# A change to a kernel

A Trainium2 kernel in raw Bass. Each change is traced through the code before it is run; then its result is given, and at the end why.

## The inputs

From the reference program:

~~~python
kernel_name = 'mk_sandwich_d2_jaxref_r8_55eb37'
~~~

The reference program's inputs, by name, type and shape:

~~~text
L0_attn_x: float32 [2, 1024, 256]
L0_attn_wq: float32 [256, 256]
L0_attn_wk: float32 [256, 64]
L0_attn_wv: float32 [256, 64]
L0_attn_wo: float32 [256, 256]
L0_ffn_W_fc: float32 [1024, 256]
L0_ffn_W_proj: float32 [256, 1024]
L1_attn_W_in: float32 [256, 1216]
L1_attn_W_out: float32 [512, 256]
L1_attn_dt_bias: float32 [64]
L1_attn_A_log: float32 [64]
L1_attn_D_param: float32 [64]
L1_attn_B_bias: float32 [64, 64]
L1_attn_C_bias: float32 [64, 64]
L1_attn_rope_freqs: float32 [64, 32]
L1_attn_norm_w: float32 [512]
L1_ffn_factors: float32 [8, 256, 256]
L1_ffn_bias: float32 [256]
~~~

## The kernel

This version passes the check below. Parts that the changes do not touch are left out, as marked.

~~~python
from contextlib import ExitStack
import numpy as np
import concourse.bass as bass
from concourse import mybir
F32 = mybir.dt.float32
BF16 = mybir.dt.bfloat16
I32 = mybir.dt.int32
ALU = mybir.AluOpType
ACT = mybir.ActivationFunctionType
AX = mybir.AxisListType.X
P = 128
BLOCKS = 4
ARENA = 39168
C = 256
KC = C // P
EPS_LN = 1e-5
H0, G0, D0, WIN = 16, 4, 16, 32
HPG = H0 // G0
SPLIT = 6 * D0
NEG = -1e30
QX_BANKS = ((0, 1, 2), (3, 6, 7))
MAX_BANKS = (0, 1, 5)
EPS_FF = float(np.finfo(np.float32).eps)
HID, GROUP = 1024, 64
HK = HID // P
HEADS, HD, NS = 64, 8, 64
DI = HEADS * HD
ROT = NS // 2
EPS_SS = 1e-6
Q = 64
PAIRS = HEADS // 2
ROUND = 1.5 * 2.0 ** 23
RANK = 8
def attention_plan(NT):
    def pieces(i):
        n = i + 1
        if n <= 4:
            nh = 4 // n
            return [(h, nh, 0, n) for h in range(0, H0, nh)]
        nh = 4 // (n - 4)
        return [p for h in range(0, H0, nh) for p in [(q, 1, 0, 4) for q in range(h, h + nh)] + [(h, nh, 4, n - 4)]]
# ... lines 42 to 69 left out
    def __init__(self, region):
        self.region, self.used = region, 0
    def take(self, *shape, dt=F32, parts=P):
        n = int(np.prod(shape))
        words = n if dt == F32 else (n + 1) // 2
        flat = self.region[0:parts, self.used:self.used + words]
        self.used += words
        if dt != F32:
            flat = flat.bitcast(dt)
        assert self.used <= self.region.shape[1], self.used
        if len(shape) == 1:
            return flat
        names = "abcdef"[:len(shape)]
        return flat.rearrange(f"p ({' '.join(names)}) -> p {' '.join(names)}", **dict(zip(names, shape)))
def build(nc, x, wq, wk, wv, wo, w_fc, w_proj, w_in, w_out, dt_bias, a_log, d_param, b_bias, c_bias, freqs, norm_w,
          factors, bias, ident_d, cos_d, sin_d, masks_d, reset_d, pick_d, spread_d, steps_d, heads_d, out):
    NB, T, _ = x.shape
    NT = T // P
# ... lines 88 to 91 left out
    with ctx:
        def sb(name, shape, dt=F32):
            return ctx.enter_context(nc.sbuf_tensor(name, shape, dt))
        def sem(name):
            return ctx.enter_context(nc.semaphore(name))
        PS = ctx.enter_context(nc.psum_tensor("PS", [P, 8, 512], F32))
        def psb(bank, n=1):
            return PS[:, bank, :].bitcast(BF16)
# ... lines 100 to 113 left out
        dpar = sb("dpar", [P, HEADS])
# ... lines 115 to 118 left out
        X = sb("X", [P, NT, C])
        S = sb("S", [P, NT, C])
        XN = S
        XT = sb("XT", [P, KC, T])
# ... lines 123 to 134 left out
        arena = Arena(region)
        def sb(name, shape, dt=F32):
            return arena.take(*shape[1:], dt=dt, parts=shape[0])
        QT = sb("QT", [SPLIT + 3, H0, T], BF16)
        KT = sb("KT", [SPLIT + 3, G0, T], BF16)
        V = sb("V", [P, NT, G0, 32])
        VW = sb("VW", [P, NT, G0, 32])
        QK = sb("QK", [P, 2, 20, D0])
        RA = sb("RA", [P, 20, D0])
        RB = sb("RB", [P, 20, D0])
# ... lines 145 to 147 left out
        QX = sb("QX", [P, 2, 20, 6, D0], BF16)
        MB = sb("MB", [P, H0, 2])
        NM = sb("NM", [P, H0])
        NR = sb("NR", [P, H0])
        MX = sb("MX", [P, 3, H0], BF16)
        MS = sb("MS", [3 * H0, P], BF16)
        ML = sb("ML", [P, H0])
        PL = sb("PL", [P, H0 * WIN])
        PLE = sb("PLE", [P, H0 * WIN])
        PLT = sb("PLT", [P, H0 * WIN])
        PB = sb("PB", [P, 2 * G0, 512])
        OG = sb("OG", [P, 512])
        OL2 = sb("OL2", [P, 2, 512])
        RG = sb("RG", [P, 2, H0])
        AG = sb("AG", [P, C])
        AL = sb("AL", [P, C])
        AG2 = sb("AG2", [P, C])
        ATT = sb("ATT", [P, KC, P])
        attention_used = arena.used
        arena = Arena(region)
        hT = arena.take(HK, T)
        HQ = arena.take(HK, 512)
        RL = arena.take(2, 512)
        YF = arena.take(KC, 512)
        w1T = arena.take(KC, HID)
        w2T = arena.take(HK, C)
        w1T_d = nc.dram_tensor("w1T_scratch", (P, KC * HID), F32, kind="Internal").ap()
        w2T_d = nc.dram_tensor("w2T_scratch", (P, HK * C), F32, kind="Internal").ap()
        arena = Arena(region)
        fac = arena.take(KC, RANK, C)
        onesc = sbl("onesc", [P, 1])
# ... lines 179 to 181 left out
        TW = arena.take(2, 2048)
        TWB = arena.take(2, 2048, dt=BF16)
        TR = arena.take(2, 2048, dt=BF16)
        TA = arena.take(2, 2048)
        TG = arena.take(2, 32)
        TGB = arena.take(2, 32, dt=BF16)
        TH = arena.take(2, 2, 32)
# ... lines 189 to 191 left out
        FR = arena.take(2, ROT, parts=PAIRS)
        FP = arena.take(3, 2, ROT, dt=BF16, parts=PAIRS)
        alog = arena.take(1)
        masks_f = arena.take(2 * P + H0 * WIN)
        arena.used = max(arena.used, attention_used)
        TWT = arena.take(2, 2048)
        steps_f = TWT[0:112, 0, 0:T]
        heads_f = TWT[:, 1, 0:4 * P]
        FE = arena.take(3, 8, P, dt=BF16, parts=PAIRS)
        ones_b = arena.take(T, dt=BF16)
        setup_used = arena.used
        arena = Arena(region)
        XS = arena.take(NT, DI)
        XV = arena.take(4, T)
        DT8 = arena.take(NT, HEADS)
        DTW = arena.take(NT, HEADS)
        ELT = arena.take(NT, HEADS)
        CD = arena.take(PAIRS, T // Q)
        MV = arena.take(PAIRS // 4, T, dt=BF16)
        shared = arena.used
        BCD = arena.take(NT, 3 * NS)
        BSQ = arena.take(NT, 2 * NS)
        DTA = arena.take(NT, HEADS)
        DTE = arena.take(NT, HEADS)
        WT = arena.take(NT, HEADS)
        BD = arena.take(NT, 4, P)
        DT = arena.take(NT, 2, HEADS)
        CUM = arena.take(T)
        LH = arena.take(T)
        LRES = arena.take(T)
        LP = arena.take(3, T, dt=BF16)
        ELH = arena.take(T)
        WH = arena.take(T)
        LCH = arena.take(PAIRS, T // Q)
        RST = arena.take(T)
        prep_used = arena.used
        arena.used = shared
        ZB = arena.take(T)
# ... lines 230 to 235 left out
        BT = arena.take(2, NT, P)
        DD = arena.take(2, T)
        SS = arena.take(2, 16, 16)
        YT = arena.take(NT, 4, HD)
        YC = arena.take(2, 512)
        MT = S[:].rearrange("p t c -> p (t c)").rearrange("p (r t) -> p r t", r=2)
        arena.used = max(arena.used, setup_used, prep_used)
        DEC = arena.take(2, 16, 16)
        UI = arena.take(4, 2, 2, HD, NT)
        US = arena.take(2, NT, 2, 2, HD, 2)
        NL = arena.take(HEADS, Q, dt=BF16)
        steps = arena.take(T, dt=BF16)
        FZ = arena.take(PAIRS, P, dt=BF16)
        heads = arena.take(4, P, dt=BF16)
        arena.used = shared
        SZ = arena.take(2, DI)
        GT = arena.take(2, DI // P, P)
        GQ = arena.take(DI)
        parts_d = nc.dram_tensor("parts_scratch", (P, 4, T), BF16, kind="Internal").ap()
        turns_d = nc.dram_tensor("turns_scratch", (PAIRS, 3, 8, P), BF16, kind="Internal").ap()
        s_w = sem("weights_loaded")
        s_wt = sem("ff_weights_staged")
        s_wb = sem("bf16_identity_ready")
# ... lines 259 to 323 left out
        s_dt = sem("dt_ready")
        s_dtt = sem("dt_transposed")
        s_dtc = sem("dt_t_ready")
        s_rst = sem("reset_loaded")
        s_lh = sem("decays_ready")
        s_lp = sem("parts_ready")
        s_lc = sem("chunk_decays_masked")
        s_eh = sem("decay_exps_ready")
        s_tk = sem("decays_transposed")
        s_tkc = sem("decays_by_token_ready")
# ... lines 334 to 340 left out
        s_nl = sem("decay_weights_loaded")
        s_mv0 = sem("first_rows_loaded")
        s_mv = sem("rows_loaded")
        s_prep = sem("token_factors_ready")
# ... lines 345 to 355 left out
        s_u = sem("inputs_ready")
        s_zc = sem("chunk_sums_ready")
# ... lines 358 to 362 left out
        s_yt = sem("pair_out_t_ready")
# ... lines 364 to 374 left out
        NLOAD = 22
        NCONST = 2
        LAST = PAIRS // 4 - 1
        def at(b, n, back=0):
            return b * PAIRS + (max(n - back, -1) + 1 if isinstance(n, int) else n - back + 1)
        @block.sync
        def _(sp):
# ... lines 382 to 410 left out
            for k in range(4):
                for q in range(3):
                    r = 32 * q + 8 * k
                    sp.dma_start(FZ[r:r + 8].rearrange("r (i k) c -> r k i c", k=4)[:, k], rates[k, q]).then_inc(s_fz, 16)
            sp.dma_start(parts_d[:, 3, :], ones_b).then_inc(s_fz, 16)
            with sp.Fori(0, NB) as b:
                sp.wait_ge(s_out, b * 16)
                sp.dma_start(X[:], x[bass.ds(b, 1), :, :].rearrange("o (t p) c -> p (o t) c", p=P)).then_inc(s_x, 16)
                for i in range(NT):
                    sp.wait_ge(s_ms, b * NT + i + 1)
# ... lines 421 to 427 left out
                sp.wait_ge(s_s, b * BLOCKS * NT + 2 * NT)
                sp.dma_start(RST, reset_d).then_inc(s_rst, 16)
                sp.wait_ge(s_lp, b + 1)
                sp.dma_start(parts_d[:, 0:3, :], LP).then_inc(s_lps, 16)
                sp.wait_ge(s_lps, (b + 1) * 16)
                sp.wait_ge(s_fz, 13 * 16)
                cum = parts_d[0:HEADS].rearrange("(i q) a t -> (q a) i t", q=8)
                low = parts_d[HEADS:].rearrange("(i q) a t -> (q a) i t", q=8)
                for lo, hi, done in ((0, 1, s_mv0), (1, PAIRS // 4, s_mv)):
                    for q in range(3):
                        sp.dma_start(MV[32 * q:32 * q + 32, lo:hi], cum[:, lo:hi]).then_inc(done, 16)
                    sp.dma_start(MV[96:128, lo:hi], low[:, lo:hi]).then_inc(done, 16)
                    if lo == 0:
                        for a in range(3):
                            sp.dma_start(NL[64 + 16 * a:80 + 16 * a], parts_d[HEADS:, a].rearrange("h (k s) -> k h s", s=Q)
                                         ).then_inc(s_nl, 16)
                def swap(n, k):
                    sp.wait_ge(s_t1, at(b, n))
                    for q in range(4):
                        sp.dma_start(T2[32 * q:32 * q + 32, k % 2, :],
                                     T1[32 * (q ^ 1):32 * (q ^ 1) + 32, k % 2, :]).then_inc(s_t2[k % 2], 16)
                swap(0, 0)
                swap(1, 1)
                def slots(it, last):
                    for k in range(4):
                        if not (last and k >= 2):
                            swap(it * 4 + k + 2, k)
# ... lines 455 to 458 left out
                sp.wait_ge(s_res, b + 1)
                sp.dma_start(out[bass.ds(b, 1), :, :].rearrange("o (t p) c -> p (o t) c", p=P), X[:]).then_inc(s_out, 16)
            sp.wait_ge(s_out, 16 * NB)
        @block.gpsimd
        def _(pool):
# ... lines 464 to 504 left out
            with pool.Fori(0, NB) as b:
# ... lines 506 to 532 left out
                        nc.gpsimd.tensor_tensor(HQ[:, 0], HQ[:, 0], HQ[:, k], ALU.add)
                        pool.drain()
                    pool.drain().then_inc(s_hs, 1)
                def slots(it):
                    for k in range(4):
                        n, r = it * 4 + k, k % 2
                        pool.wait_ge(s_pm, at(b, n))
                        nc.gpsimd.tensor_tensor(PB1[:, r], PB1[:, r], PB2, ALU.add).then_inc(s_bb, 1)
                        nc.gpsimd.tensor_tensor(PC1[:, r], PC1[:, r], PC2, ALU.add).then_inc(s_bc, 1)
                slots(0)
                with pool.Fori(1, LAST) as it:
# ... lines 544 to 546 left out
        def _(act):
            def transposed_input(b, block):
                for i in range(NT):
                    act.wait_ge(s_xtp, b * BLOCKS * NT + block * NT + i + 1)
                    nc.scalar.copy(XT[:, :, i * P:(i + 1) * P],
                                   PS[:, 6 + i % 2, 0:KC * P].rearrange("p (k t) -> p k t", k=KC)).then_inc(s_xt, 1)
            act.wait_ge(s_w, 16 * NLOAD)
            nc.scalar.copy(identb[:], ident[:])
            nc.scalar.copy(masks[:], masks_f).then_inc(s_wb, 1)
            nc.scalar.activation(rate[64:128], alog[64:128], ACT.Exp)
            act.drain()
            nc.scalar.mul(rate[64:128], rate[64:128], -1.0).then_inc(s_na, 1)
            act.wait_ge(s_ex, 2)
            nc.scalar.copy(rows[:], PS[:, 4, 0:4 * PAIRS].rearrange("p (k r) -> p k r", k=4)).then_inc(s_rp, 1)
            for u in range(8):
                act.wait_ge(s_wtp, u + 1)
                nc.scalar.copy(TWT[:, u // 4, (u % 4) * 512:(u % 4 + 1) * 512], PS[:, u % 4, :]).then_inc(s_wtc, 1)
            act.wait_ge(s_wtc, 8)
            act.dma_start(w1T_d, TWT[:, 0]).then_inc(s_wts, 16)
# ... lines 566 to 570 left out
            with act.Fori(0, NB) as b:
# ... lines 572 to 633 left out
                for half in range(2):
# ... lines 635 to 645 left out
                    for c in range(KC):
                        act.wait_ge(s_yf, b * 4 + half * 2 + c + 1)
                        act.wait_ge(s_y, b * 4 + half * 2)
                        nc.scalar.copy(YF[:, c], PS[:, 5 + c, :]).then_inc(s_yfc, 1)
                    for j in range(2):
                        act.wait_ge(s_y, b * 4 + half * 2 + j + 1)
                        i = half * 4 + 2 * j
                        nc.scalar.copy(S[:, i:i + 2, :].rearrange("p t c -> p (t c)"), PS[:, (7, 5)[j], :]).then_inc(s_s, 2)
                transposed_input(b, 2)
                for i in range(NT):
                    act.wait_ge(s_in, b * NT + i + 1)
                    nc.scalar.copy(XS[:, i, :], PS[:, i % 2, :])
                    nc.scalar.copy(BCD[:, i, :], PS[:, 2 + i % 2, 0:3 * NS]).then_inc(s_inc, 1)
                act.wait_ge(s_ab, b + 1)
                nc.scalar.activation(DTE, DTA, ACT.Abs)
                act.drain()
                nc.scalar.activation(DTE, DTE, ACT.Exp, scale=-1.0)
                act.drain()
                nc.scalar.activation(DTE, DTE, ACT.Ln, bias=1.0).then_inc(s_lg, 1)
                act.wait_ge(s_lh, b + 1)
                nc.scalar.activation(ELH[64:128], LH[64:128], ACT.Exp)
                nc.scalar.activation(WH[64:128], WH[64:128], ACT.Exp).then_inc(s_eh, 1)
                act.wait_ge(s_tk, b + 1)
                nc.scalar.copy(ELT, PS[:, 1, :].rearrange("p (t h) -> p t h", t=NT))
                nc.scalar.activation(CD, PS[:, 3, :].rearrange("p (r k) -> p r k", r=PAIRS), ACT.Exp)
                nc.scalar.copy(WT, PS[:, 2, :].rearrange("p (t h) -> p t h", t=NT)).then_inc(s_tkc, 1)
                for i in range(NT):
                    act.wait_ge(s_bdt, b * NT + i + 1)
                    nc.scalar.copy(XV[:, :, i * P:(i + 1) * P],
                                   PS[:, 6 + i % 2, :].rearrange("p (k t) -> p k t", k=4)).then_inc(s_xv, 1)
                def whole_turns(n, k):
                    act.wait_ge(s_zm, at(b, n))
                    act.wait_ge(s_pm, at(b, n, 2))
                    nc.scalar.activation(T1[:, k % 2], PS[:, 0:2, :].rearrange("p k t -> p (k t)"), ACT.Identity,
                                         bias=roundc[:], scale=1.0).then_inc(s_tr, 1)
                def sines(n, k):
                    act.wait_ge(s_zw, at(b, n))
                    nc.scalar.activation(T1[:, k % 2], ZB, ACT.Sin, scale=-6.283185).then_inc(s_t1, 1)
                def spread_decays(n, k):
                    act.wait_ge(s_ss, at(b, n, 2))
                    nc.scalar.copy(DEC[:, k % 2, :, 1:16],
                                   CD[:, bass.ds(n, 1), 0:15].to_broadcast([P, 16, 15])).then_inc(s_d0, 1)
                def turn_copy(n, k, half):
                    act.wait_ge(s_tb, at(b, n, 1) * 2 + 1 + half)
                    act.wait_ge(s_zc, at(b, n, 2))
                    nc.scalar.copy(BT[:, k % 2, 4 * half:4 * half + 4].rearrange("p t n -> p (t n)"),
                                   PS[:, 4, :]).then_inc(s_btc, 1)
                def decays(n, k):
                    act.wait_ge(s_dp, at(b, n))
                    act.wait_ge(s_mt, at(b, n, 2))
                    nc.scalar.activation(DD[:, k % 2], PS[:, 0:2, :].rearrange("p k t -> p (k t)"),
                                         ACT.Exp).then_inc(s_de, 1)
                def out_copy(n, k):
                    act.wait_ge(s_yt, at(b, n))
                    act.wait_ge(s_yi, at(b, n, 2))
                    nc.scalar.copy(YC[:, k % 2], PS[:, 6, :]).then_inc(s_yc, 1)
                def slots(it, first, last):
                    for k in range(4):
                        n = it * 4 + k
                        spread_decays(n, k)
                        if not (last and k >= 2):
                            whole_turns(n + 2, k)
                        turn_copy(n, k, 0)
                        if not (last and k >= 2):
                            sines(n + 2, k)
                        if not (first and k == 0):
                            out_copy(n - 1, k + 3)
                        decays(n, k)
                        turn_copy(n, k, 1)
                for k in range(2):
                    whole_turns(k, k)
                    sines(k, k)
                slots(0, True, False)
                with act.Fori(1, LAST) as it:
                    slots(it, False, False)
                slots(LAST, False, True)
                out_copy(PAIRS - 1, 1)
                for i in range(NT + 2):
# ... lines 724 to 727 left out
                    if 0 < i <= NT:
                        n = i - 1
                        act.drain()
                        act.wait_ge(s_gg, b * NT + n + 1)
                        nc.scalar.activation(GQ, XS[:, n, :], ACT.Square, accum_out=gs[:, n:n + 1]).then_inc(s_sq, 1)
                        act.wait_ge(s_gt, b * NT + n + 1)
                        act.wait_ge(s_so, b * NT + max(n - 1, 0))
                        nc.scalar.copy(GT[:, n % 2], PS[:, 2 + n % 2, :].rearrange("p (k t) -> p k t", k=4)).then_inc(s_gtc, 1)
                    if i > 1:
                        n = i - 2
                        act.wait_ge(s_so, b * NT + n + 1)
                        nc.scalar.copy(S[:, n, :], PS[:, 4 + n % 2, 0:C]).then_inc(s_s, 1)
                transposed_input(b, 3)
        @block.vector
        def _(dve):
            def moments(src, arrived=None):
                for i in range(NT):
                    if arrived is not None:
                        dve.wait_ge(s_s, arrived + i + 1)
                    nc.vector.bn_stats(bst[:, i, :], src[:, i, :])
                dve.drain()
                for i in range(NT):
                    nc.vector.bn_aggr(mv[:, i, :], bst[:, i, :])
                dve.drain()
            def root(dst, width=NT):
                w = slice(0, width)
                nc.vector.tensor_scalar(seed[:, w], var[:, w].bitcast(I32), 1, None, ALU.logical_shift_right)
                nc.vector.tensor_scalar(nwt[:, 1, w], var[:, w], -0.5, None, ALU.mult)
                dve.drain()
                nc.vector.tensor_scalar(rs0[:, w].bitcast(I32), seed[:, w], -1, 0x5F3759DF, ALU.mult, ALU.add)
                dve.drain()
                for step in range(3):
                    nc.vector.tensor_tensor(nwt[:, 0, w], rs0[:, w], rs0[:, w], ALU.mult)
                    dve.drain()
                    nc.vector.tensor_tensor(nwt[:, 0, w], nwt[:, 0, w], nwt[:, 1, w], ALU.mult)
                    dve.drain()
                    nc.vector.scalar_tensor_tensor(dst[:, w] if step == 2 else rs0[:, w], nwt[:, 0, w], 1.5,
                                                   rs0[:, w], ALU.add, ALU.mult)
                    dve.drain()
            def norm_input():
                moments(X)
                nc.vector.tensor_scalar(var[:, 0:NT], mv[:, :, 1], EPS_LN, None, ALU.add)
                dve.drain()
                root(rstd)
                for i in range(NT):
                    nc.vector.tensor_scalar(XN[:, i, :], X[:, i, :], mv[:, i, 0:1], rstd[:, i:i + 1], ALU.subtract,
                                            ALU.mult).then_inc(s_xn, 1)
# ... lines 775 to 831 left out
            with dve.Fori(0, NB) as b:
# ... lines 833 to 926 left out
                dve.drain()
                nc.vector.tensor_scalar(var[:, 0:2 * NT], var[:, 0:2 * NT], 1.0 / NS, EPS_SS, ALU.mult, ALU.add)
                dve.wait_ge(s_lg, b + 1)
                nc.vector.scalar_tensor_tensor(DT[:, :, 0], DTA, 0.0, DTE, ALU.max, ALU.add)
                nc.vector.scalar_tensor_tensor(DT[:, :, 1], DTA, 0.0, DTE, ALU.max, ALU.add).then_inc(s_dt, 1)
                dve.drain()
                root(rstd, 2 * NT)
                nc.vector.tensor_scalar(DT8, DT[:, :, 0], float(NS) ** -0.5, None, ALU.mult)
                dve.wait_ge(s_dtt, b + 1)
                dve.wait_ge(s_rst, (b + 1) * 16)
                nc.vector.tensor_tensor_scan(CUM, RST, PS[:, 4:6, :].rearrange("p k t -> p (k t)"), 0.0, ALU.mult, ALU.add)
                dve.drain()
                nc.vector.tensor_scalar(LH, CUM, rate[:], None, ALU.mult)
                dve.drain()
                lh = LH[64:128].rearrange("h (k s) -> h k s", s=Q)
                nc.vector.tensor_tensor(WH[64:128].rearrange("h (k s) -> h k s", s=Q),
                                        lh[:, :, Q - 1:Q].to_broadcast([HEADS, T // Q, Q]), lh, ALU.subtract).then_inc(s_lh, 1)
                nc.vector.tensor_copy(LP[:, 0], LH)
                nc.vector.memset(PS[:, 5, :], 0.0)
                dve.drain()
# ... lines 947 to 952 left out
                dve.drain()
                nc.vector.tensor_tensor(LP[:, 2], LRES, LP[:, 1], ALU.subtract).then_inc(s_lp, 1)
                for i in range(NT):
                    for w in range(2):
# ... lines 957 to 963 left out
                        last = nc.vector.tensor_scalar(o[:, :, 1, :], vb, sc, None, ALU.mult)
                    last.then_inc(s_bd, 1)
                dve.wait_ge(s_tkc, b + 1)
                nc.vector.tensor_tensor(DTW, DT8, WT, ALU.mult).then_inc(s_prep, 1)
                def reduce_turns(n, k):
                    dve.wait_ge(s_tr, at(b, n))
                    dve.wait_ge(s_t1, at(b, n, 1))
                    nc.vector.scalar_tensor_tensor(ZB, T1[:, k % 2], ROUND, PS[:, 0:2, :].rearrange("p k t -> p (k t)"),
                                                   ALU.subtract, ALU.subtract).then_inc(s_zw, 1)
                def products(n, k):
                    dve.wait_ge(s_t2[k % 2], b * PAIRS * 32 + (n - k % 2) * 32 + 64)
                    dve.wait_ge(s_g, at(b, n, 2))
                    dve.wait_ge(s_bc, at(b, n, 1))
                    dve.wait_ge(s_yt, at(b, n, 2))
                    g = lambda j: rows[:, j, bass.ds(n, 1)]
                    nc.vector.scalar_tensor_tensor(PB1[:, k % 2], XV[:, 0], g(0), T1[:, k % 2], ALU.add, ALU.mult)
                    nc.vector.scalar_tensor_tensor(PB2, XV[:, 1], g(1), T2[:, k % 2], ALU.add, ALU.mult)
                    nc.vector.scalar_tensor_tensor(PC1[:, k % 2], XV[:, 2], g(2), T1[:, k % 2], ALU.add, ALU.mult)
                    nc.vector.scalar_tensor_tensor(PC2, XV[:, 3], g(3), T2[:, k % 2], ALU.add, ALU.mult).then_inc(s_pm, 1)
                def inputs(n, k):
                    dve.wait_ge(s_zc, at(b, n, 3))
                    dve.wait_ge(s_yt, at(b, n, 3))
                    m = k // 2 % 2
                    x = XS[:, :, bass.ds(n * 16, 32)]
                    each = x.rearrange("p t (r h d) -> p t r h d", r=2, h=2)
                    all4 = x.rearrange("p t (e d) -> p t e d", d=HD)
                    for c in range(2):
                        for h in range(2):
                            q, t = slice(64 * c, 64 * c + 64), slice(64 * h, 64 * h + 64)
                            f = DT8[q, :, bass.ds(n * 2, 4)].rearrange("p t (r h) -> p t r h", h=2)[:, :, :, h]
                            nc.vector.tensor_tensor(UI[t, 2 * m:2 * m + 2, c, h].rearrange("p r d t -> p t r d"),
                                                    each[q, :, :, h], f.unsqueeze(3).to_broadcast([64, NT, 2, HD]), ALU.mult)
                    for c in range(2):
                        q = slice(64 * c, 64 * c + 64)
                        nc.vector.tensor_tensor(US[q, m, :, :, :, :, c].rearrange("p t r h d -> p t (r h) d"), all4[q],
                                                DTW[q, :, bass.ds(n * 2, 4)].unsqueeze(3).to_broadcast([64, NT, 4, HD]), ALU.mult)
                    dve.drain()
                    d = dpar[:, bass.ds(n * 2, 4)].unsqueeze(1).unsqueeze(3).to_broadcast([P, NT, 4, HD])
                    nc.vector.tensor_tensor(all4, all4, d, ALU.mult).then_inc(s_u, 2)
                def mixing(n, k):
                    dve.wait_ge(s_g, at(b, n))
                    dve.wait_ge(s_de, at(b, n))
                    dve.wait_ge(s_yt, at(b, n, 2))
                    nc.vector.tensor_tensor(MT[:, k % 2].rearrange("p (k t) -> p k t", k=2), PS[:, 2:4, :],
                                            DD[:, k % 2].rearrange("p (k t) -> p k t", k=2), ALU.mult).then_inc(s_mt, 1)
                    dve.wait_ge(s_zc, at(b, n))
                    dve.wait_ge(s_d0, at(b, n))
                    nc.vector.tensor_tensor_scan(SS[:, k % 2].rearrange("p e k -> p (e k)"),
                                                 DEC[:, k % 2].rearrange("p e k -> p (e k)"),
                                                 PS[:, 5, 15:271], 0.0, ALU.mult, ALU.add).then_inc(s_ss, 1)
                def pair_outputs(n):
                    dve.wait_ge(s_yi, at(b, n + 1))
                    e = ELT[:, :, bass.ds(n * 2, 4)].unsqueeze(3).to_broadcast([P, NT, 4, HD])
                    y = PS[:, 7, :].rearrange("p (y t e d) -> p y t e d", y=2, t=NT, d=HD)
                    nc.vector.tensor_tensor(YT, y[:, 0], e, ALU.mult)
                    dve.drain()
                    nc.vector.tensor_tensor(YT, YT, y[:, 1], ALU.add)
                    dve.drain()
                    own = XS[:, :, bass.ds(n * 16, 32)].rearrange("p t (e d) -> p t e d", d=HD)
                    nc.vector.tensor_tensor(own, own, YT, ALU.add).then_inc(s_yd, 2)
                def slots(it, first, last):
                    for k in range(4):
                        n = it * 4 + k
                        products(n, k)
                        if not (first and k == 0):
                            mixing(n - 1, k + 3)
                        if not (last and k >= 2):
                            reduce_turns(n + 2, k)
                        if k % 2 == 1 and not (first and k == 1):
                            pair_outputs(n - 3)
                        if k % 2 == 1 and not (last and k == 3):
                            inputs(n + 1, k + 1)
                reduce_turns(0, 0)
                reduce_turns(1, 1)
                inputs(0, 0)
                slots(0, True, False)
                with dve.Fori(1, LAST) as it:
                    slots(it, False, False)
# ... lines 1042 to 1044 left out
                for i in range(NT):
                    dve.wait_ge(s_sz, b * NT + i + 1)
                    nc.vector.tensor_tensor(XS[:, i, :], XS[:, i, :], SZ[:, i % 2], ALU.mult).then_inc(s_gg, 1)
                dve.wait_ge(s_sq, (b + 1) * NT)
                nc.vector.tensor_scalar(var[:, 0:NT], gs[:], 1.0 / DI, EPS_SS, ALU.mult, ALU.add)
# ... lines 1050 to 1070 left out
        def _(pe):
# ... lines 1072 to 1092 left out
            def transpose_input(b, block):
                for i in range(NT):
                    pe.wait_ge(s_xn, b * BLOCKS * NT + block * NT + i + 1)
                    pe.wait_ge(s_xt, b * BLOCKS * NT + block * NT + max(i - 1, 0))
                    for k in range(KC):
                        last = tr(PS[:, 6 + i % 2, k * P:(k + 1) * P], XN[:, i, k * P:(k + 1) * P], ident[:])
                    last.then_inc(s_xtp, 1)
                pe.wait_ge(s_xt, b * BLOCKS * NT + (block + 1) * NT)
            pe.wait_ge(s_rp, 1)
            pe.wait_ge(s_wtc, 8)
            with pe.Fori(0, NB) as b:
# ... lines 1104 to 1133 left out
                def out_products(n):
                    i, j = units[n * G0][1:3]
                    if j == 0:
                        pe.wait_ge(s_og, b * NT + i)
                    for g in range(G0):
                        v = n * G0 + g
                        pe.wait_ge(s_p, b * nunits + v + 1)
                        mm(PS[32 * g:32 * g + 32, 4, :], V[:, j, g, :], PB[:, v % (2 * G0), :], start=j == 0, stop=j == i,
                           tile_position=(0, 32 * g), skip_group_check=True).then_inc(s_pv, 1)
# ... lines 1143 to 1288 left out
                def phases(it, k):
                    n = it * 4 + k
                    pe.wait_ge(s_de, at(b, n, 3))
                    for half in range(2):
                        last = mm(PS[:, half, :], flat(FZ[0:96, bass.ds(n, 1), :]),
                                  flat(MV[0:96, bass.ds(it, 1), half * 512:(half + 1) * 512]), start=True, stop=True)
                    last.then_inc(s_zm, 1)
                def decay_args(it, k, ahead):
                    n = it * 4 + k
                    if ahead:
                        pe.wait_ge(s_zw, at(b, n + 2))
                    pe.wait_ge(s_de, at(b, n, 1))
                    for half in range(2):
                        t = slice(half * 512, (half + 1) * 512)
                        mm(PS[:, half, :], NL[0:112, bass.ds(n * 2, 2), :].rearrange("r h s -> r (h s)"), steps[0:112, t],
                           start=True, stop=False)
                        last = mm(PS[:, half, :], heads[:, k, :], flat(MV[:, bass.ds(it, 1), t]), start=False, stop=True)
                    last.then_inc(s_dp, 1)
                def turn(n, k, half):
                    r = k % 2
                    if half == 0:
                        pe.wait_ge(s_bb, at(b, n))
                    pe.wait_ge(s_btc, at(b, n, 1) * 2 + half)
                    for i in range(4 * half, 4 * half + 4):
                        last = tr(PS[:, 4, (i % 4) * P:(i % 4 + 1) * P], PB1[:, r, i * P:(i + 1) * P], ident[:])
                    last.then_inc(s_tb, 1)
                def gram(n, k, half):
                    r = k % 2
                    if half == 0:
                        pe.wait_ge(s_w, 16 * NLOAD)
                        pe.wait_ge(s_bc, at(b, n))
                        pe.wait_ge(s_mt, at(b, n, 1))
                    for i in range(4 * half, 4 * half + 4):
                        for h in range(2):
                            for c in range(2):
                                t = slice(i * P + 64 * c, i * P + 64 * c + 64)
                                q = slice(64 * h, 64 * h + 64)
                                last = mm(PS[q, 2 + half, (i % 4) * P + 64 * c:(i % 4) * P + 64 * c + 64],
                                          PB1[q, r, t], PC1[q, r, t], start=True, stop=True, tile_position=(64 * h, 64 * h))
                    if half == 1:
                        last.then_inc(s_g, 1)
                def chunk_sums(n, k):
                    pe.wait_ge(s_btc, at(b, n) * 2)
                    pe.wait_ge(s_u, at(b, n))
                    pe.wait_ge(s_ss, at(b, n, 1))
                    m, r = k // 2 % 2, k % 2
                    for i in range(NT):
                        for h in range(2):
                            w = 2 if i < NT - 1 else 1
                            to = PS[64 * h:64 * h + 64, 5, 16:272].rearrange("p (e k) -> p e k", k=16)
                            last = mm(to[:, 8 * h:8 * h + 8, 2 * i:2 * i + w], BT[:, r, i, 64 * h:64 * h + 64],
                                      US[:, m, i, r, h, :, 0:w], start=True, stop=True, tile_position=(0, 64 * h))
                    last.then_inc(s_zc, 1)
                def outputs(n, k):
                    r, slot = k % 2, k % 4
                    pe.wait_ge(s_ss, at(b, n))
                    pe.wait_ge(s_u, at(b, n))
                    pe.wait_ge(s_yc, at(b, n, 1))
                    states = SS[:, r].rearrange("p e k -> p (e k)").rearrange("p (j k) -> p k j", k=8)
                    each = PC1[:, r].rearrange("p (c k t) -> p k c t", c=2, k=8)
                    for i in range(NT):
                        g, o = i // 2, i % 2 * P
                        mm(PS[32 * g:32 * g + 32, 6, o:o + P].rearrange("p (c t) -> p c t", c=2), states[:, i], each[:, i],
                           start=True, stop=True, tile_position=(0, 32 * g))
                    each = MT[:, r].rearrange("p (c k t) -> p k c t", c=2, k=8)
                    for i in range(NT):
                        g, o = i // 2, i % 2 * P
                        own = UI[:, slot, i % 2].rearrange("p h d t -> p (h d t)").rearrange("p (j t) -> p t j", t=4)
                        last = mm(PS[32 * g:32 * g + 32, 6, 256 + o:256 + o + P].rearrange("p (c t) -> p c t", c=2),
                                  own[:, g], each[:, i], start=True, stop=True, tile_position=(0, 32 * g))
                    last.then_inc(s_yt, 1)
                def turn_outputs(n, k):
                    r = k % 2
# ... lines 1362 to 1372 left out
                def slots(it, first, last_):
                    for k in range(4):
                        n = it * 4 + k
                        turn(n, k, 0)
                        if not (first and k == 0):
                            outputs(n - 1, k + 3)
                        decay_args(it, k, not (last_ and k >= 2))
                        gram(n, k, 0)
                        turn(n, k, 1)
                        gram(n, k, 1)
                        if first and k == 0:
                            pe.wait_ge(s_mv, (b + 1) * 4 * 16)
                        if k == 0:
                            phases(it, 3)
                        elif not last_:
                            phases(it + 1, k - 1)
                        chunk_sums(n, k)
                        if not (first and k == 0):
                            turn_outputs(n - 1, k + 3)
# ... lines 1392 to 1395 left out
                for k in range(3):
                    if k:
                        pe.wait_ge(s_zw, b * PAIRS + k)
                    phases(0, k)
                pe.wait_ge(s_nl, (b + 1) * 3 * 16)
                slots(0, True, False)
                with pe.Fori(1, LAST) as it:
# ... lines 1403 to 1434 left out
def constants(T):
    t = np.arange(T, dtype=np.float32)
    inv_freq = (1.0 / 10000.0 ** (np.arange(0, D0, 2, dtype=np.float32) / D0)).astype(np.float32)
    angles = t[:, None] * np.concatenate([inv_freq, inv_freq])[None, :]
    cos, sin = np.cos(angles).astype(np.float32), np.sin(angles).astype(np.float32)
    sin[:, 0:D0 // 2] *= -1
    by_tile = lambda a: np.ascontiguousarray(a.reshape(T // P, P, D0).transpose(1, 0, 2))
    r = np.arange(P)
    masks = np.concatenate([
        np.where(r[None, :] > r[:, None], NEG, 0.0),
        np.where(r[:, None] > r[None, :], NEG, 0.0),
        np.tile(np.where(np.arange(WIN)[None, :] > (r % WIN)[:, None], NEG, 0.0), (1, H0)),
    ], axis=1).astype(np.float32)
    return dict(
        ident=np.eye(P, dtype=np.float32), cos=by_tile(cos), sin=by_tile(sin), masks=masks,
        reset=np.where((r < HEADS)[:, None], 1.0, np.arange(T)[None, :] % Q != 0).astype(np.float32),
        pick=(r[:, None, None] == 32 * (r[None, None, 0:64] // 16) + 2 * (r[None, None, 0:64] % 16) + r[None, 0:2, None]
              ).astype(np.float32),
        spread=np.concatenate([r[0:HEADS, None] // 2 == r[None, 0:PAIRS], r[0:HEADS, None] % 2 == r[None, :] // 64],
                              axis=1).astype(np.float32),
        steps=np.concatenate([
            np.where(r[0:64, None] > np.arange(T)[None, :] % Q, NEG, 0.0),
            np.where(r[0:48, None] % 16 == np.arange(T)[None, :] // Q, -1.0, 0.0),
        ], axis=0).astype(np.float32),
        heads=np.stack([(r[:, None] >= 96) & ((r[:, None] - 96) // 8 == k) & (r[:, None] % 4 < 3)
                        & (r[:, None] % 8 // 4 == r[None, :] // 64) for k in range(4)], axis=1
                       ).reshape(P, 4 * P).astype(np.float32))
_INS = ["L0_attn_x", "L0_attn_wq", "L0_attn_wk", "L0_attn_wv", "L0_attn_wo", "L0_ffn_W_fc", "L0_ffn_W_proj",
        "L1_attn_W_in", "L1_attn_W_out", "L1_attn_dt_bias", "L1_attn_A_log", "L1_attn_D_param", "L1_attn_B_bias",
        "L1_attn_C_bias", "L1_attn_rope_freqs", "L1_attn_norm_w", "L1_ffn_factors", "L1_ffn_bias"]
_CONSTANTS = ["ident", "cos", "sin", "masks", "reset", "pick", "spread", "steps", "heads"]
def kernel(**inputs):
    import numpy as _np
    import concourse.bacc as _bacc
    from concourse import mybir as _mybir
    from concourse.bass_utils import run_bass_kernel_spmd as _run
    nc = _bacc.Bacc("TRN2", target_bir_lowering=False, num_devices=1)
    made = constants(inputs["L0_attn_x"].shape[1])
    arrays, args = {}, []
    for name in _INS + _CONSTANTS:
        a = _np.ascontiguousarray(inputs[name] if name in _INS else made[name])
        arrays[f"in_{name}_dram"] = a
        args.append(nc.dram_tensor(f"in_{name}_dram", a.shape, _mybir.dt.from_np(a.dtype), kind="ExternalInput").ap())
    shape = inputs["L0_attn_x"].shape
    args.append(nc.dram_tensor("out_0_dram", shape, _mybir.dt.float32, kind="ExternalOutput").ap())
# ... lines 1480 to 1483 left out
~~~

## The check

Each version is built for the chip and then run in the instruction-level simulator with its race detector on. The run must end, and the outputs must be finite and agree with the reference within bounds. A version can fail by a data race, a semaphore race, a deadlock, NaN or inf, wrong values, a read of memory that it has not written, or a refusal by the build. The simulator fills memory that was never written with NaN and refuses most reads of bytes that still belong to an earlier tile.

## Change 1, to the kernel above

~~~diff
--- before.py
+++ after.py
@@ -10,7 +10,7 @@
 AX = mybir.AxisListType.X
 P = 128
 BLOCKS = 4
-ARENA = 39168
+ARENA = 41984
 C = 256
 KC = C // P
 EPS_LN = 1e-5
@@ -203,8 +203,7 @@
         arena = Arena(region)
         XS = arena.take(NT, DI)
         XV = arena.take(4, T)
-        DT8 = arena.take(NT, HEADS)
-        DTW = arena.take(NT, HEADS)
+        XW = arena.take(NT, DI)
         ELT = arena.take(NT, HEADS)
         CD = arena.take(PAIRS, T // Q)
         MV = arena.take(PAIRS // 4, T, dt=BF16)
@@ -218,12 +217,14 @@
         DT = arena.take(NT, 2, HEADS)
         CUM = arena.take(T)
         LH = arena.take(T)
-        LRES = arena.take(T)
+        LRES = BSQ.rearrange("p t n -> p (t n)")
         LP = arena.take(3, T, dt=BF16)
         ELH = arena.take(T)
         WH = arena.take(T)
         LCH = arena.take(PAIRS, T // Q)
-        RST = arena.take(T)
+        LQ = arena.take(3, T, dt=BF16)
+        RST = LQ.rearrange("p q t -> p (q t)").bitcast(F32)[:, 0:T]
+        LN, LS = WH, CUM
         prep_used = arena.used
         arena.used = shared
         ZB = arena.take(T)
@@ -252,6 +253,7 @@
         GT = arena.take(2, DI // P, P)
         GQ = arena.take(DI)
         parts_d = nc.dram_tensor("parts_scratch", (P, 4, T), BF16, kind="Internal").ap()
+        sources_d = nc.dram_tensor("sources_scratch", (HEADS, 3, T), BF16, kind="Internal").ap()
         turns_d = nc.dram_tensor("turns_scratch", (PAIRS, 3, 8, P), BF16, kind="Internal").ap()
         s_w = sem("weights_loaded")
         s_wt = sem("ff_weights_staged")
@@ -327,6 +329,9 @@
         s_rst = sem("reset_loaded")
         s_lh = sem("decays_ready")
         s_lp = sem("parts_ready")
+        s_ln = sem("log_steps_ready")
+        s_lq = sem("source_parts_ready")
+        s_lqs = sem("source_parts_stored")
         s_lc = sem("chunk_decays_masked")
         s_eh = sem("decay_exps_ready")
         s_tk = sem("decays_transposed")
@@ -437,10 +442,12 @@
                     for q in range(3):
                         sp.dma_start(MV[32 * q:32 * q + 32, lo:hi], cum[:, lo:hi]).then_inc(done, 16)
                     sp.dma_start(MV[96:128, lo:hi], low[:, lo:hi]).then_inc(done, 16)
-                    if lo == 0:
-                        for a in range(3):
-                            sp.dma_start(NL[64 + 16 * a:80 + 16 * a], parts_d[HEADS:, a].rearrange("h (k s) -> k h s", s=Q)
-                                         ).then_inc(s_nl, 16)
+                sp.wait_ge(s_lq, b + 1)
+                sp.dma_start(sources_d, LQ[64:128]).then_inc(s_lqs, 16)
+                sp.wait_ge(s_lqs, (b + 1) * 16)
+                for a in range(3):
+                    sp.dma_start(NL[64 + 16 * a:80 + 16 * a], sources_d[:, a].rearrange("h (k s) -> k h s", s=Q)
+                                 ).then_inc(s_nl, 16)
                 def swap(n, k):
                     sp.wait_ge(s_t1, at(b, n))
                     for q in range(4):
@@ -533,6 +540,14 @@
                         nc.gpsimd.tensor_tensor(HQ[:, 0], HQ[:, 0], HQ[:, k], ALU.add)
                         pool.drain()
                     pool.drain().then_inc(s_hs, 1)
+                pool.wait_ge(s_lh, b + 1)
+                nc.gpsimd.tensor_tensor(LQ[64:128, 0], LS[64:128], onesc[64:128].to_broadcast([HEADS, T]), ALU.mult)
+                pool.drain()
+                nc.gpsimd.tensor_tensor(LS[64:128], LS[64:128], LQ[64:128, 0], ALU.subtract)
+                pool.drain()
+                nc.gpsimd.tensor_copy(LQ[64:128, 1], LS[64:128])
+                pool.drain()
+                nc.gpsimd.tensor_tensor(LQ[64:128, 2], LS[64:128], LQ[64:128, 1], ALU.subtract).then_inc(s_lq, 1)
                 def slots(it):
                     for k in range(4):
                         n, r = it * 4 + k, k % 2
@@ -662,6 +677,9 @@
                 nc.scalar.activation(DTE, DTE, ACT.Exp, scale=-1.0)
                 act.drain()
                 nc.scalar.activation(DTE, DTE, ACT.Ln, bias=1.0).then_inc(s_lg, 1)
+                act.wait_ge(s_dtt, b + 1)
+                nc.scalar.activation(LN[64:128], PS[64:128, 4:6, :].rearrange("p k t -> p (k t)"), ACT.Ln,
+                                     scale=float(NS) ** -0.5).then_inc(s_ln, 1)
                 act.wait_ge(s_lh, b + 1)
                 nc.scalar.activation(ELH[64:128], LH[64:128], ACT.Exp)
                 nc.scalar.activation(WH[64:128], WH[64:128], ACT.Exp).then_inc(s_eh, 1)
@@ -699,6 +717,21 @@
                     act.wait_ge(s_yt, at(b, n))
                     act.wait_ge(s_yi, at(b, n, 2))
                     nc.scalar.copy(YC[:, k % 2], PS[:, 6, :]).then_inc(s_yc, 1)
+                def inputs(n, k):
+                    act.wait_ge(s_zc, at(b, n, 3))
+                    act.wait_ge(s_yt, at(b, n, 3))
+                    m = k // 2 % 2
+                    x = XS[:, :, bass.ds(n * 16, 32)].rearrange("p t (r h d) -> p t r h d", r=2, h=2)
+                    for c in range(2):
+                        for h in range(2):
+                            q, t = slice(64 * c, 64 * c + 64), slice(64 * h, 64 * h + 64)
+                            for r in range(2):
+                                nc.scalar.copy(UI[t, 2 * m + r, c, h].rearrange("p d t -> p t d"), x[q, :, r, h])
+                    w = XW[:, :, bass.ds(n * 16, 32)].rearrange("p t (e d) -> p t e d", d=HD)
+                    for c in range(2):
+                        q = slice(64 * c, 64 * c + 64)
+                        last = nc.scalar.copy(US[q, m, :, :, :, :, c].rearrange("p t r h d -> p t (r h) d"), w[q])
+                    last.then_inc(s_u, 2)
                 def slots(it, first, last):
                     for k in range(4):
                         n = it * 4 + k
@@ -712,9 +745,13 @@
                             out_copy(n - 1, k + 3)
                         decays(n, k)
                         turn_copy(n, k, 1)
+                        if k % 2 == 1 and not (last and k == 3):
+                            inputs(n + 1, k + 1)
                 for k in range(2):
                     whole_turns(k, k)
                     sines(k, k)
+                act.wait_ge(s_prep, b + 1)
+                inputs(0, 0)
                 slots(0, True, False)
                 with act.Fori(1, LAST) as it:
                     slots(it, False, False)
@@ -927,20 +964,22 @@
                 dve.drain()
                 nc.vector.tensor_scalar(var[:, 0:2 * NT], var[:, 0:2 * NT], 1.0 / NS, EPS_SS, ALU.mult, ALU.add)
                 dve.wait_ge(s_lg, b + 1)
-                nc.vector.scalar_tensor_tensor(DT[:, :, 0], DTA, 0.0, DTE, ALU.max, ALU.add)
-                nc.vector.scalar_tensor_tensor(DT[:, :, 1], DTA, 0.0, DTE, ALU.max, ALU.add).then_inc(s_dt, 1)
+                nc.vector.scalar_tensor_tensor(DT[:, :, 0], DTA, 1e-30, DTE, ALU.max, ALU.add)
+                nc.vector.scalar_tensor_tensor(DT[:, :, 1], DTA, 1e-30, DTE, ALU.max, ALU.add).then_inc(s_dt, 1)
                 dve.drain()
                 root(rstd, 2 * NT)
-                nc.vector.tensor_scalar(DT8, DT[:, :, 0], float(NS) ** -0.5, None, ALU.mult)
                 dve.wait_ge(s_dtt, b + 1)
                 dve.wait_ge(s_rst, (b + 1) * 16)
                 nc.vector.tensor_tensor_scan(CUM, RST, PS[:, 4:6, :].rearrange("p k t -> p (k t)"), 0.0, ALU.mult, ALU.add)
                 dve.drain()
                 nc.vector.tensor_scalar(LH, CUM, rate[:], None, ALU.mult)
                 dve.drain()
-                lh = LH[64:128].rearrange("h (k s) -> h k s", s=Q)
+                lh, ls = (a[64:128].rearrange("h (k s) -> h k s", s=Q) for a in (LH, LS))
+                dve.wait_ge(s_ln, b + 1)
+                nc.vector.tensor_tensor(LS[64:128], LH[64:128], LN[64:128], ALU.subtract)
+                dve.drain()
                 nc.vector.tensor_tensor(WH[64:128].rearrange("h (k s) -> h k s", s=Q),
-                                        lh[:, :, Q - 1:Q].to_broadcast([HEADS, T // Q, Q]), lh, ALU.subtract).then_inc(s_lh, 1)
+                                        lh[:, :, Q - 1:Q].to_broadcast([HEADS, T // Q, Q]), ls, ALU.subtract).then_inc(s_lh, 1)
                 nc.vector.tensor_copy(LP[:, 0], LH)
                 nc.vector.memset(PS[:, 5, :], 0.0)
                 dve.drain()
@@ -964,7 +1003,9 @@
                         last = nc.vector.tensor_scalar(o[:, :, 1, :], vb, sc, None, ALU.mult)
                     last.then_inc(s_bd, 1)
                 dve.wait_ge(s_tkc, b + 1)
-                nc.vector.tensor_tensor(DTW, DT8, WT, ALU.mult).then_inc(s_prep, 1)
+                nc.vector.tensor_tensor(XW.rearrange("p t (h d) -> p (t h) d", d=HD), XS.rearrange("p t (h d) -> p (t h) d", d=HD),
+                                        WT.rearrange("p t h -> p (t h)").unsqueeze(2).to_broadcast([P, NT * HEADS, HD]),
+                                        ALU.mult).then_inc(s_prep, 1)
                 def reduce_turns(n, k):
                     dve.wait_ge(s_tr, at(b, n))
                     dve.wait_ge(s_t1, at(b, n, 1))
@@ -980,26 +1021,6 @@
                     nc.vector.scalar_tensor_tensor(PB2, XV[:, 1], g(1), T2[:, k % 2], ALU.add, ALU.mult)
                     nc.vector.scalar_tensor_tensor(PC1[:, k % 2], XV[:, 2], g(2), T1[:, k % 2], ALU.add, ALU.mult)
                     nc.vector.scalar_tensor_tensor(PC2, XV[:, 3], g(3), T2[:, k % 2], ALU.add, ALU.mult).then_inc(s_pm, 1)
-                def inputs(n, k):
-                    dve.wait_ge(s_zc, at(b, n, 3))
-                    dve.wait_ge(s_yt, at(b, n, 3))
-                    m = k // 2 % 2
-                    x = XS[:, :, bass.ds(n * 16, 32)]
-                    each = x.rearrange("p t (r h d) -> p t r h d", r=2, h=2)
-                    all4 = x.rearrange("p t (e d) -> p t e d", d=HD)
-                    for c in range(2):
-                        for h in range(2):
-                            q, t = slice(64 * c, 64 * c + 64), slice(64 * h, 64 * h + 64)
-                            f = DT8[q, :, bass.ds(n * 2, 4)].rearrange("p t (r h) -> p t r h", h=2)[:, :, :, h]
-                            nc.vector.tensor_tensor(UI[t, 2 * m:2 * m + 2, c, h].rearrange("p r d t -> p t r d"),
-                                                    each[q, :, :, h], f.unsqueeze(3).to_broadcast([64, NT, 2, HD]), ALU.mult)
-                    for c in range(2):
-                        q = slice(64 * c, 64 * c + 64)
-                        nc.vector.tensor_tensor(US[q, m, :, :, :, :, c].rearrange("p t r h d -> p t (r h) d"), all4[q],
-                                                DTW[q, :, bass.ds(n * 2, 4)].unsqueeze(3).to_broadcast([64, NT, 4, HD]), ALU.mult)
-                    dve.drain()
-                    d = dpar[:, bass.ds(n * 2, 4)].unsqueeze(1).unsqueeze(3).to_broadcast([P, NT, 4, HD])
-                    nc.vector.tensor_tensor(all4, all4, d, ALU.mult).then_inc(s_u, 2)
                 def mixing(n, k):
                     dve.wait_ge(s_g, at(b, n))
                     dve.wait_ge(s_de, at(b, n))
@@ -1015,11 +1036,13 @@
                     dve.wait_ge(s_yi, at(b, n + 1))
                     e = ELT[:, :, bass.ds(n * 2, 4)].unsqueeze(3).to_broadcast([P, NT, 4, HD])
                     y = PS[:, 7, :].rearrange("p (y t e d) -> p y t e d", y=2, t=NT, d=HD)
+                    own = XS[:, :, bass.ds(n * 16, 32)].rearrange("p t (e d) -> p t e d", d=HD)
+                    d = dpar[:, bass.ds(n * 2, 4)].unsqueeze(1).unsqueeze(3).to_broadcast([P, NT, 4, HD])
                     nc.vector.tensor_tensor(YT, y[:, 0], e, ALU.mult)
+                    nc.vector.tensor_tensor(own, own, d, ALU.mult)
                     dve.drain()
                     nc.vector.tensor_tensor(YT, YT, y[:, 1], ALU.add)
                     dve.drain()
-                    own = XS[:, :, bass.ds(n * 16, 32)].rearrange("p t (e d) -> p t e d", d=HD)
                     nc.vector.tensor_tensor(own, own, YT, ALU.add).then_inc(s_yd, 2)
                 def slots(it, first, last):
                     for k in range(4):
@@ -1031,11 +1054,8 @@
                             reduce_turns(n + 2, k)
                         if k % 2 == 1 and not (first and k == 1):
                             pair_outputs(n - 3)
-                        if k % 2 == 1 and not (last and k == 3):
-                            inputs(n + 1, k + 1)
                 reduce_turns(0, 0)
                 reduce_turns(1, 1)
-                inputs(0, 0)
                 slots(0, True, False)
                 with dve.Fori(1, LAST) as it:
                     slots(it, False, False)
@@ -1373,9 +1393,9 @@
                 def slots(it, first, last_):
                     for k in range(4):
                         n = it * 4 + k
-                        turn(n, k, 0)
                         if not (first and k == 0):
                             outputs(n - 1, k + 3)
+                        turn(n, k, 0)
                         decay_args(it, k, not (last_ and k >= 2))
                         gram(n, k, 0)
                         turn(n, k, 1)
@@ -1468,7 +1488,7 @@
     import concourse.bacc as _bacc
     from concourse import mybir as _mybir
     from concourse.bass_utils import run_bass_kernel_spmd as _run
-    nc = _bacc.Bacc("TRN2", target_bir_lowering=False, num_devices=1)
+    nc = _bacc.Bacc("TRN2", target_bir_lowering=False, num_devices=1, dynamic_dma_scratch_size=4096)
     made = constants(inputs["L0_attn_x"].shape[1])
     arrays, args = {}, []
     for name in _INS + _CONSTANTS:
~~~

### Trace

1. The diff, hunk by hunk.
 - `ARENA` goes to 41984.
 - `DT8` and `DTW` go, and `XW` (NT, DI) comes.
 - `LRES` aliases `BSQ`; `LQ` is new; `RST` views `LQ`; `LN` is `WH` and `LS` is `CUM`.
 - New DRAM `sources_d`; new semaphores `s_ln`, `s_lq`, `s_lqs`.
 - SP loads `NL` from `sources_d`.
 - Pool splits `LS` into three bf16 parts.
 - ACT takes a Ln of PS banks 4:6, and takes over `inputs`, gated by `s_prep`.
 - DVE clamps at 1e-30, forms `LS` and `XW`, loses `inputs`, and multiplies by `dpar` in `pair_outputs`.
 - PE puts `outputs(n-1)` before `turn(n,k,0)`.
 - The DMA scratch becomes 4096.

2. Does the arena hold? In words, `shared` = XS 4096 + XV 4096 + XW 4096 + ELT 512 + CD 512 + MV 4096 = 17408.
 - Prep adds BCD 1536, BSQ 1024, DTA, DTE and WT 1536, BD 4096, DT 1024, CUM 1024, LH 1024, LP 1536, ELH 1024, WH 1024, LCH 512, LQ 1536: 16896, giving 34304.
 - The pair loop adds 17152, with T1, T2, PB1 and PC1 at 2048 each and PB2 and PC2 at 1024: 34560.
 - The tail is DEC 512, UI 1024, US 1024, NL 2048, steps 512, FZ 2048, heads 256: 7424. Total 41984, exactly `ARENA`.
 - The old sum, 31744 + 7424 = 39168, matches the old constant, so `setup_used` was at most 31744.
 - Growth is 2816 words, 11264 bytes. If the scratch parameter is bytes per partition, 16384 to 4096 returns 12288, so the total shrinks. Pool's own DMAs, if any, are in lines left out.

3. Is the algebra the same? The old input was x·dt/8 and the weight exp(LH_t − LH_s). Now `LS` = LH − ln(dt/8). Steps rows 64 to 111 carry −1, so the exponent is LH_t − LH_s + ln(dt/8), and raw x in `UI` is right. `WH` = LH_end − LS, so after Exp `WT` holds decay times dt/8, and `XW` = XS·WT equals the old x·DTW. The clamp keeps dt ≥ 1e-30; times 1/8 it is 1.25e-31, a normal fp32, whose log is near −71. No inf arises. Three bf16 parts carry about 24 bits.

4. `LN` shares bytes with `WH`. ACT writes `LN[64:128]` after `s_dtt`, DVE waits `s_ln` and forms `LS`, drains, then overwrites `WH`. ACT exponentiates `WH` only after `s_lh`. The drain closes the read-then-overwrite.

5. `LS` shares bytes with `CUM`. `LH` was computed and drained first. The last printed DVE read of `LS` is the op that increments `s_lh`, and Pool's `pool.wait_ge(s_lh, b + 1)` precedes its in-place subtract. Pool drains between dependent ops. DVE lines 947 to 952 are left out, so any use of `CUM` there is not visible.

6. `RST` shares bytes with `LQ`. The scan reads it before `s_lh`, and Pool writes after. At words 32768 to 33791 it lies beyond the ff arena (18432) and attention (about 23900 from printed takes). The next trip's load waits `s_s` in that trip.

7. `LRES` over `BSQ`: the printed statistics are already in `var` when `LRES` is needed, and DVE drains in between.

8. Do pair buffers overwrite `LS` or `LQ` too early? Taking the hidden takes in order, `PC1` covers LS and SS/YT/YC cover LQ. The first `products(0)` waits `s_t2[0]`, raised by SP's `swap`, which SP issues after `s_lq` and `s_lqs`. So Pool is finished and the LQ store has landed. `SS` and `YC` come later still.

9. `sources_d` is written and read with `s_lqs` at (b+1)·16 between, the full count that the Trainium skill's DMA page requires. Shapes: store 64×3×1024; load 16×64×64 into `NL[64+16a:80+16a]`. `s_nl` still gets 3·16 per trip, matching PE's wait. The next trip's rewrite follows PE's use of NL through the output chain.

10. `onesc` is read on Pool as [64,1] broadcast. Its writer is left out; its name and `sbl` suggest a persistent column of ones. Fp32 inputs with bf16 output are legal in SBUF.

11. ACT's Ln and DVE's scan both start after `s_dtt` and both read banks 4 and 5, partitions 64 to 127. Does this conflict? The Trainium skill's PSUM page says reads against reads in one bank and quadrant collide on silicon, and nothing orders this pair. No bytes are changed by either, so a byte-level race detector has no writer to name. DVE's `memset(PS[:, 5, :])` follows its `s_ln` wait, and PE's next bank 4 write follows `s_bb`, hence `s_pm`, hence `s_ln`. This stays a risk, not a definite refusal.

12. `inputs` on ACT: n = 0, then 2, ..., 30. `s_u` becomes 2, 4, ..., 32 per trip; PE needs n+1. For n = 4, m = 0: the waits give `s_zc` and `s_yt` ≥ 2, so pairs 0 and 1 have released slots 0, 1 and US[0]. Slice n = 30 reads columns 480 to 511. Output `UI` is [64, 8, 8], and `US` has three free dims on both sides. ACT shifts partitions only by 64. ACT writes with the increment on the last copy, its queue being strict FIFO.

13. Is XS still raw when ACT reads it? DVE in slot n odd rewrites pairs n−3 and n−2; ACT reads n+1 and n+2. For the same pair, `pair_outputs(m)` waits `s_yi` for m+1, behind PE's `outputs(m+1)`, which waited `s_u`. The multiply by `dpar` touches `own` while the other op touches `YT`; drains separate the final add. `XW` is made from raw XS before the loop and ACT waits `s_prep`.

14. Deadlock by the PE swap? `outputs(n-1)` needs `s_ss` from `mixing(n-1)`, which follows `products(n)`: that needs `s_t2` for n, `s_g` n−2, `s_bc` n−1, `s_yt` n−2. None needs `turn(n)`. `mixing(n-1)` needs `s_zc` for n−1, from PE's previous slot, and `s_de`, `s_d0` for n−1. `s_yc` for n−2 is in ACT slot n−1.
 - ACT's `inputs(n+1)` at the end of slot n waits only for n−2 and is first needed by `chunk_sums(n+1)`.
 - In the first trip `inputs(0,0)` follows `sines(1)`, which DVE's `reduce_turns(1)` feeds without `s_u`.
 - The last trip skips `inputs` at k = 3. `turn_outputs` is partly left out, but its place is unchanged.

15. Shifted regions: BCD at 17408 now covers part of `w2T` (16384 to 18431). ACT writes it after `s_in`, behind the ff matmuls on PE. XW covers `HQ`, long consumed. WT (in T2) is read before DVE's `s_zw`, which precedes `s_t1` and the swap.

16. Weighing: sums, counts and chains close. The riskiest access is ACT's Ln on banks 4:6 beside the scan; its only write hazard closes by `dve.wait_ge(s_ln, b + 1)`. Unseen residue is the scratch size, `onesc` and lines 947 to 952. The forecast is a pass.

Verdict before the run: it passes the check (chance of passing: 76 in 100).

### Result

The version failed with a data race.

~~~text
PsumBankConflict: PSUM bank conflict (core 0): DVE READ(PS) and the earlier Activation READ(PS) both use PSUM bank 4, partitions 64-95, and nothing orders them: the earlier instruction is Activation instruction #373 and engine DVE is only synchronized with Activation instructions through #372.
Prior Instruction I-1991 : ACT Activation wait:S[dt_transposed]>=R[Activation_tmp_719] out=[dt.float32@region_set+2718208:[[41984, 64], [1, 1024]]] in=[dt.float32@PS_set+264192:[[4096, 64], [1, 1024]], 0, 0.125, 0] func=ActivationFunctionType.Ln  update:S[log_steps_ready]++1
Current Instruction I-4210 : DVE TensorScalarPtr wait:S[reset_loaded]>=R[DVE_tmp_2778] out=[dt.float32@region_set+26624:[[41984, 128], [1, 1024]]] in=[dt.float32@region_set+32768:[[41984, 128], [1, 1024]], 0, dt.float32@PS_set+2048:[[4096, 128], [1, 1024]]] op0=AluOpType.mult reverse0=False op1=AluOpType.add reverse1=False apply_transpose=False is_tensor_scalar_addr=False is_scalar_tensor_tensor=True is_tensor_tensor_scan=True negate_second_output=False 
~~~

## Trying a fix

Step 11 found it: Activation #373 is its Ln and I-4210, the TensorScalarPtr, its scan; both read bank 4, partitions 64-95. The later `dve.wait_ge(s_ln, b + 1)` is too late for the scan, as DVE knows Activation only through #372. That wait belongs before the scan.

~~~diff
--- before.py
+++ after.py
@@ -971,4 +971,5 @@
                 dve.wait_ge(s_dtt, b + 1)
                 dve.wait_ge(s_rst, (b + 1) * 16)
+                dve.wait_ge(s_ln, b + 1)
                 nc.vector.tensor_tensor_scan(CUM, RST, PS[:, 4:6, :].rearrange("p k t -> p (k t)"), 0.0, ALU.mult, ALU.add)
                 dve.drain()
@@ -976,5 +977,4 @@
                 dve.drain()
                 lh, ls = (a[64:128].rearrange("h (k s) -> h k s", s=Q) for a in (LH, LS))
-                dve.wait_ge(s_ln, b + 1)
                 nc.vector.tensor_tensor(LS[64:128], LH[64:128], LN[64:128], ALU.subtract)
                 dve.drain()
~~~

The Ln raises `s_ln` on completion, so its reads of banks 4 and 5 end before the scan begins. ACT reaches the Ln on `s_lg` work and `s_dtt` alone, neither of which needs the scan, so no cycle arises. The count stays b + 1 and no space changes. The subtract into `LS` still follows the wait. The remaining risk is a later fault that this early stop hid, in the Pool split, the moved `inputs` or the aliases. Chance of passing: 77 in 100.

The patched version passed the check.

The run confirms that the moved wait orders the Ln before the scan, and the check finds no second fault behind it; the patched version was not run on a chip. The patch cures the fault without a new semaphore or count. It gives up the overlap of the Ln with the scan. The opposite order, from the scan to the Ln, could be had with a new increment on the scan, which raises no semaphore, and a wait on it before the Ln; `s_lh` cannot serve, because DVE raises it only after its wait for `s_ln`. DVE's wait for `s_ln` would then have to stay after the scan.

## Why change 1 failed

The Trainium skill's PSUM page decides the case: two engines may not use one bank and 32-partition quadrant at once, reads against reads included. Before the change DVE's scan was the one printed reader of these banks between `s_dtt` and `s_lh`, so the wait on `s_dtt` was enough. A run on a chip could go wrong: the page reports PSUM_COLLISION, status 1004 and mostly wrong data for overlapping ScalarE and VectorE reads.

The trace in hindsight. Step 11 went wrong in its conclusion. It found the exact pair, stated that reads against reads collide and that "nothing orders this pair", then closed with "a byte-level race detector has no writer to name" and called it "a risk, not a definite refusal". That the detector works only by bytes was assumed. The check lists a data race as a failure without limiting it to bytes that are written, and the page's rule is by bank and quadrant, not by address. The shared `s_dtt` wait and the late `dve.wait_ge(s_ln, b + 1)` were enough to forecast a failure. Step 16 repeated the error by asking only about the write hazard.

Step 6's figures hold as far as the print goes: the feed-forward takes are 8192 + 4096 + 1024 + 1024 + 2048 + 2048 = 18432 words, and the printed attention takes add up to 23880, though lines 145 to 147 among them are left out. Step 15 says XW covers `HQ`; XW spans words 8192 to 12287, and `HQ` spans exactly those, so that stands.

To carry over. When a change gives a second engine an access to PSUM, a read or a write, check that completion waits, direct or in a chain, order it against every other engine's access to the same bank and 32-partition quadrant, reads included; one producer's semaphore that releases two consumers does not by itself order them with each other.
